# A change to a kernel

A Trainium2 kernel in raw Bass. Each change is traced through the code before it is run; then its result is given, and at the end why.

## The inputs

From the reference program:

~~~python
kernel_name = 'mk_rec_standalone_d1_rec_r8_cf6735'
_drawn_inputs = setup_inputs
def setup_inputs(seed: int=0):
    np.random.seed(seed)
    _w = jnp.asarray
    def _rec_inputs():
        import jax
        import jax.numpy as jnp
        _rk = jax.random.key(seed)
        r_sparse_embed = -0.000928989 + 1.00043 * jax.random.normal(jax.random.fold_in(_rk, 1), (512, 32, 16), jnp.float32)
        return r_sparse_embed
    r_sparse_embed = _rec_inputs()
    def _L0_rec_setup():
        import jax, jax.numpy as jnp
        import numpy as np
        NUM_FIELD = 32
        EMBED_DIM = 16
        BATCH = 256
        def _cin(x0, conv_params, split_flags):
            B, _, D = x0.shape
            x = x0
            results = []
            for (W, b), split in zip(conv_params, split_flags):
                h = x.shape[1]
                z = jnp.einsum('bhd,bmd->bhmd', x, x0).reshape(B, h * x0.shape[1], D)
                xk = jax.nn.relu(jnp.einsum('oc,bcd->bod', W, z) + b[None, :, None])
                if split:
                    half = xk.shape[1] // 2
                    x, xk = (xk[:, :half], xk[:, half:])
                else:
                    x = xk
                results.append(xk)
            return jnp.sum(jnp.concatenate(results, axis=1), axis=2)
        key = jax.random.key(seed)
        ks = jax.random.split(key, 6)
        def xavier(k, shape):
            fan_in, fan_out = (shape[1], shape[0])
            lim = np.sqrt(6.0 / (fan_in + fan_out))
            return jax.random.uniform(k, shape, jnp.float32, -lim, lim)
        sparse_embed = jax.random.normal(ks[0], (BATCH, NUM_FIELD, EMBED_DIM), jnp.float32)
        W1 = xavier(ks[1], (128, NUM_FIELD * 32))
        W2 = xavier(ks[2], (128, NUM_FIELD * 64))
        W3 = xavier(ks[3], (128, NUM_FIELD * 64))
        Wo = jax.random.normal(ks[4], (1, 256), jnp.float32) * np.sqrt(2.0 / (256 + 1))
        return {'sparse_embed': sparse_embed, 'W1': W1, 'b1': jnp.zeros((128,), jnp.float32), 'W2': W2, 'b2': jnp.zeros((128,), jnp.float32), 'W3': W3, 'b3': jnp.zeros((128,), jnp.float32), 'Wo': Wo, 'bo': jnp.zeros((1,), jnp.float32)}
    _L0_rec_all = _L0_rec_setup()
    _L0_rec_in = {k: v for k, v in _L0_rec_all.items() if k in ('W1', 'b1', 'W2', 'b2', 'W3', 'b3', 'Wo', 'bo')}
    del _L0_rec_all
    return {'r_sparse_embed': r_sparse_embed, 'L0_rec_W1': _L0_rec_in['W1'], 'L0_rec_b1': _L0_rec_in['b1'], 'L0_rec_W2': _L0_rec_in['W2'], 'L0_rec_b2': _L0_rec_in['b2'], 'L0_rec_W3': _L0_rec_in['W3'], 'L0_rec_b3': _L0_rec_in['b3'], 'L0_rec_Wo': _L0_rec_in['Wo'], 'L0_rec_bo': _L0_rec_in['bo']}
def setup_inputs(seed=0):
    import zlib
    import numpy as np
    out = dict(_drawn_inputs(seed))
    spreads = {'L0_rec_b1': (0.0, 0.1), 'L0_rec_b2': (0.0, 0.1), 'L0_rec_b3': (0.0, 0.1)}
    factors = {}
    for name, (base, spread) in spreads.items():
        noise = np.random.default_rng([zlib.crc32(name.encode()), seed]).standard_normal(out[name].shape)
        drawn = base * np.exp(spread * noise) if base else spread * noise
        out[name] = jnp.asarray(drawn.astype(out[name].dtype))
    for name, factor in factors.items():
        out[name] = (out[name] * factor).astype(out[name].dtype)
    return out
~~~

## The kernel

This version passes the check below.

~~~python
from contextlib import ExitStack
import concourse.bass as bass
from concourse import mybir
F32 = mybir.dt.float32
F32R = mybir.dt.float32r
ALU = mybir.AluOpType
ACT = mybir.ActivationFunctionType
AX_X = mybir.AxisListType.X
P = 128
Q = 32
D = 16
BATCH = 512
N = BATCH * D
CH = 512
NCHUNK = N // CH
SAMPLES = CH // D
EARLY = BATCH - SAMPLES
HALF = 64
X_HALF = {1: slice(0, HALF), 2: slice(HALF, P)}
RESULTS = {1: slice(HALF, P), 2: slice(0, HALF), 3: slice(0, P)}
GT = 4
RING = 3
SPLIT = {1: (2,), 2: (3, 3, 3, 3), 3: (3, 3, 3, 3)}
BY_DVE = {1: (1,), 2: (1, 0, 1, 0), 3: (1, 0, 1, 0)}
ZX_BANK = {0: 1, 1: 0, 3: 1, 5: 0, 7: 1}
X_TILE = {1: 2, 2: 3, 3: 3}
POOL_TILE = {1: 3, 2: 1, 3: 1}
QUARTER = {1: 1, 2: 0, 3: 0}
ROWS = 2 * Q
PARTS = 3
ZT = 4
GROUPS = {layer: len(s) for layer, s in SPLIT.items()}
PER_ITER = sum(GROUPS.values())
DVE_PER_ITER = sum(n for by_dve in BY_DVE.values() for n in by_dve)
FIRST = {1: 0, 2: GROUPS[1], 3: GROUPS[1] + GROUPS[2]}
NATIVE_GROUPS = 5
NATIVE_CUT = 2
BSLOTS = 3
XSLOTS = 2
NAT1 = GT - SPLIT[1][0]
XT = GT + 2
XQ = GT
XREP = GT + 1
LOOP = (4, NCHUNK - 2)
LAYERS = {1: (2, 1, 3), 2: (3, 1, 2)}
DIRECT = {2: (1, 1), 3: (1, 0)}
HALVED = 3
def tile_places(layer):
    native = [(g, t) for g, s in enumerate(SPLIT[layer]) for t in range(GT - s)]
    split = [(g, t) for g, s in enumerate(SPLIT[layer]) for t in range(GT - s, GT)]
    return native, split
def split_part(layer, part):
    if layer == 1:
        return slice(0, sum(SPLIT[1]))
    middle = sum(SPLIT[layer][:GROUPS[layer] // 2])
    return (slice(0, middle), slice(middle, sum(SPLIT[layer])))[part]
def layers_of(i):
    return [layer for layer in in_order(i) if exists(i - layer + 1)]
def in_order(i):
    return LAYERS.get(i, (1, 2, 3)) if isinstance(i, int) else (1, 2, 3)
def positions(i):
    return [FIRST[layer] + g for layer in in_order(i) for g in range(GROUPS[layer])]
def groups_before(i):
    if isinstance(i, int) and (i < 2 or i > NCHUNK):
        return sum(GROUPS[layer] for k in range(i) for layer in layers_of(k))
    return i * PER_ITER + (sum(GROUPS[layer] for k in range(2) for layer in layers_of(k)) - 2 * PER_ITER)
def dve_tiles_before(i):
    if isinstance(i, int) and (i < 2 or i > NCHUNK):
        return sum(by_dve for k in range(i) for *_, by_dve in dve_tiles(k))
    return i * DVE_PER_ITER + (sum(by_dve for k in range(2) for *_, by_dve in dve_tiles(k)) - 2 * DVE_PER_ITER)
def dve_tiles(i):
    order = [(layer, g) for layer in layers_of(i) for g in range(GROUPS[layer])]
    return [(layer, g, 0 if is_native(groups_before(i) + k) else BY_DVE[layer][g])
            for k, (layer, g) in enumerate(order)]
def groups_through(layer, c):
    i = c + layer - 1
    if isinstance(i, int):
        here = layers_of(i)
        return groups_before(i) + sum(GROUPS[k] for k in here[:here.index(layer) + 1])
    return groups_before(i) + FIRST[layer] + GROUPS[layer]
def is_native(q):
    return isinstance(q, int) and q < NATIVE_GROUPS
def i_is(i, number):
    return isinstance(i, int) and i == number
def exists(chunk):
    return not isinstance(chunk, int) or 0 <= chunk < NCHUNK
def steps(i):
    found, q, e = [], groups_before(i), dve_tiles_before(i)
    for layer, g, by_dve in dve_tiles(i):
        found.append((FIRST[layer] + g, layer, g, q + len(found), e))
        e = e + by_dve
    return found
def parts_of(layer, g):
    by_dve = BY_DVE[layer][g]
    return GT - SPLIT[layer][g], GT + QUARTER[layer] - by_dve, by_dve
def slot_of(i, k):
    return (groups_before(i) + k) % RING if isinstance(i, int) else k % RING
assert groups_before(2) % RING == 0 and PER_ITER % RING == 0
def iterate(engine, body, last):
    for i in range(LOOP[0]):
        body(i)
    with engine.Fori(LOOP[0], LOOP[1]) as i:
        body(i)
    for i in range(LOOP[1], last + 1):
        body(i)
def cin_kernel(nc, xt, pick, w1, w2, w3, cols, bo, out):
    with ExitStack() as ctx:
        def sb(name, shape, dt=F32):
            return ctx.enter_context(nc.sbuf_tensor(name, shape, dt))
        def sem(name):
            return ctx.enter_context(nc.semaphore(name))
        nat = {layer: len(tile_places(layer)[0]) for layer in (1, 2, 3)}
        spl = {layer: len(tile_places(layer)[1]) for layer in (1, 2, 3)}
        w1_sb = sb("w1_sb", [P, 2 * GT + 2, P])
        w_raw = {1: sb("w1_sum", [P, GT * GROUPS[1], P]), 2: sb("w2_raw", [P, GT * GROUPS[2], P]),
                 3: sb("w3_raw", [P, GT * GROUPS[3], P])}
        wh = {layer: sb(f"w{layer}_high", [P, spl[layer], P], F32R) for layer in (1, 2, 3)}
        wl = {layer: sb(f"w{layer}_low", [P, spl[layer], P], F32R) for layer in (1, 2, 3)}
        wq_raw = w1_sb[:, 2 * GT:, :]
        wq = sb("wq", [P, 2, P], F32R)
        cols_sb = sb("cols_sb", [P, 5])
        bo_sb = sb("bo_sb", [1, 1])
        shifted = sb("shifted", [P, XSLOTS * XT * CH])
        b_fac = sb("b_fac", [P, BSLOTS * 8 * CH])
        z = sb("z", [P, RING, ZT, CH])
        zh = sb("zh", [P, RING, PARTS, CH], F32R)
        zl = sb("zl", [P, RING, PARTS, CH], F32R)
        x_out = {layer: sb(f"x{layer}_sb", [P, CH]) for layer in (1, 2)}
        results12 = sb("results12", [P, CH])
        results3 = sb("results3", [P, CH])
        a_rep = {2: sb("a2_rep", [P, 2, CH]), 3: sb("a3_rep", [P, 2, CH])}
        z_fifth = results3
        pick_sb = w_raw[3][0:Q, 0:2 * GT, :]
        pooled12 = sb("pooled12", [P, BATCH + SAMPLES])
        pooled3 = sb("pooled3", [P, BATCH])
        terms = sb("terms", [P, EARLY])
        ones = sb("ones", [P, 1])
        out_sb = sb("out_sb", [1, BATCH])
        def psum(name, shape):
            return ctx.enter_context(nc.psum_tensor(name, shape, F32))
        x_ps = psum("x_ps", [P, CH])
        a_ps = psum("a_ps", [P, 2, CH])
        zx_ps = psum("zx_ps", [P, 2, CH])
        y_ps = {layer: psum(f"y{layer}_ps", [P, CH]) for layer in (1, 2, 3)}
        w1_loaded = sem("w1_loaded")
        w1_rest_loaded = sem("w1_rest_loaded")
        w_loaded = {2: (sem("w2_loaded"), sem("w2_rest_loaded")),
                    3: (sem("w3_loaded"), sem("w3_rest_loaded"))}
        cols_loaded = sem("cols_loaded")
        bo_loaded = sem("bo_loaded")
        w1_summed = sem("w1_summed")
        w1_rest_summed = sem("w1_rest_summed")
        w_rounded = {layer: sem(f"w{layer}_rounded") for layer in (1, 2, 3)}
        w_split = {layer: sem(f"w{layer}_split") for layer in (1, 2, 3)}
        wq_rounded = sem("wq_rounded")
        wq_made = sem("wq_made")
        x0_loaded = sem("x0_loaded")
        x_loaded = sem("x_loaded")
        fields_loaded = sem("fields_loaded")
        pick_loaded = sem("pick_loaded")
        b0_picked = sem("b0_picked")
        b0_made = sem("b0_made")
        b_half_loaded = {c: (sem(f"b{c}_loaded"), sem(f"b{c}_rest_loaded")) for c in range(1, HALVED)}
        b_loaded = sem("b_loaded")
        x_in_psum = sem("x_in_psum")
        a_spread = {2: (sem("a2_0_spread"), sem("a2_1_spread")),
                    3: (sem("a3_0_spread"), sem("a3_1_spread"))}
        a_in_psum = {2: (sem("a2_0_in_psum"), sem("a2_1_in_psum")),
                     3: (sem("a3_0_in_psum"), sem("a3_1_in_psum"))}
        z_native_ready = sem("z_native_ready")
        z_ready = sem("z_ready")
        zh_ready = sem("zh_ready")
        zl_ready = sem("zl_ready")
        zx_ready = sem("zx_ready")
        zxh_ready = sem("zxh_ready")
        zxl_ready = sem("zxl_ready")
        pick_banks = (zx_ps[:, 0, :], zx_ps[:, 1, :], x_ps[:], y_ps[3][:])
        z_fifth_ready = sem("z_fifth_ready")
        group_used = sem("group_used")
        x_ready = {layer: sem(f"x{layer}_ready") for layer in (1, 2)}
        results_ready = {layer: sem(f"results{layer}_ready") for layer in (1, 2, 3)}
        pooled12_done = sem("pooled12_done")
        pooled3_done = sem("pooled3_done")
        zeros_set = sem("zeros_set")
        ones_set = sem("ones_set")
        terms_made = sem("terms_made")
        last_begun = sem("last_begun")
        out_summed = sem("out_summed")
        out_ready = sem("out_ready")
        out_stored = sem("out_stored")
        LAST = (NCHUNK - 1) * ROWS * CH
        X_DMAS, B_DMAS, A_DMAS = 8, 4, (2, 3)
        def bank(layer, c):
            return y_ps[2] if layer == 3 and i_is(c, NCHUNK - 1) else y_ps[layer]
        block = ctx.enter_context(nc.Block())
        @block.sync
        def _(sp):
            def rows_of(c, first, partitions, tiles):
                run = bass.AP(xt.tensor, first * CH, partitions + tiles[:-1] + [[1, LAST + tiles[-1][1]]])
                n = bass.ds(c * (ROWS * CH), tiles[-1][1])
                return run[:, n] if len(tiles) == 1 else run[:, :, n]
            def load_x(c):
                if not isinstance(c, int) or c > 1:
                    sp.wait_ge(x_loaded, (c - 1) * (16 * X_DMAS))
                place = (c % XSLOTS) * (XT * CH)
                loaded = x0_loaded if i_is(c, 0) else x_loaded
                for r in range(P // Q):
                    sp.dma_start(shifted[Q * r:Q * r + Q, bass.ds(place, GT * CH)],
                                 rows_of(c, GT * r, [[CH, Q]], [[1, GT * CH]])).then_inc(loaded, 16)
                    if r > 0 or not i_is(c, 0):
                        load_ends(c, r, place, loaded)
            def load_ends(c, r, place, loaded):
                ends = shifted[Q * r:Q * r + Q, bass.ds(place + XQ * CH, 2 * CH)].rearrange("p (t n) -> p t n", t=2)
                sp.dma_start(ends, rows_of(c, Q // 2, [[CH, Q]], [[Q // 2 * CH, 2], [1, CH]])).then_inc(loaded, 16)
            def load_b(c, parts=None):
                if not isinstance(c, int) or c > HALVED:
                    sp.wait_ge(b_loaded, (c - HALVED) * (16 * B_DMAS))
                if not isinstance(c, int) or c >= BSLOTS:
                    sp.wait_ge(z_native_ready, groups_before(c))
                for j, end, loaded in parts or ((0, 8, b_loaded),):
                    size = (end - j) * CH
                    dst = b_fac[:, bass.ds((c % BSLOTS) * (8 * CH) + j * CH, size)]
                    for m in range(4):
                        sp.dma_start(dst[Q * m:Q * m + Q], rows_of(c, 8 * m + j, [[0, Q]], [[1, size]])
                                     ).then_inc(loaded, 16)
            def spread(layer, c, halves=(0, 1)):
                sp.wait_ge(x_ready[layer], c + 1)
                top = X_HALF[layer].start
                for k, to, rows, count in ((0, 0, 0, 2), (0, 2, 0, 2), (1, 1, 0, 2), (1, 3, 0, 1), (1, 0, 1, 1)):
                    if k in halves:
                        sp.dma_start(a_rep[layer + 1][Q * to:Q * (to + count), k, :],
                                     x_out[layer][top + Q * rows:top + Q * (rows + count), :]
                                     ).then_inc(a_spread[layer + 1][k], 16)
            def load_w(layer, w, part):
                middle = nat[layer] + split_part(layer, 0).stop
                tiles = slice(0, middle) if part == 0 else slice(middle, GT * GROUPS[layer])
                sp.dma_start(w_raw[layer][:, tiles, :], w[:, tiles, :]).then_inc(w_loaded[layer][part], 16)
            def load_b_half(c, j):
                load_b(c, ((4 * j, 4 * j + 4, b_half_loaded[c][j]),))
            load_ends(0, 0, 0, fields_loaded)
            sp.dma_start(pick_sb, pick).then_inc(pick_loaded, 16)
            load_x(0)
            sp.dma_start(w1_sb[:, 0:2 * NAT1], w1[:, 0:2 * NAT1]).then_inc(w1_loaded, 16)
            sp.dma_start(w1_sb[:, 2 * NAT1:], w1[:, 2 * NAT1:]).then_inc(w1_rest_loaded, 16)
            sp.dma_start(cols_sb[:], cols).then_inc(cols_loaded, 16)
            load_w(2, w2, 0)
            load_w(2, w2, 1)
            load_x(1)
            sp.wait_ge(b0_picked, 2 * GT)
            load_w(3, w3, 0)
            load_w(3, w3, 1)
            sp.wait_ge(x_ready[1], 1)
            load_x(2)
            load_b_half(1, 0)
            load_b_half(1, 1)
            spread(2, 0, (1,))
            load_b_half(2, 0)
            spread(1, 1)
            load_b_half(2, 1)
            load_x(3)
            sp.dma_start(bo_sb[:], bo).then_inc(bo_loaded, 16)
            def body(i):
                if i_is(i, 0) or i_is(i, 1):
                    return
                if exists(i):
                    spread(1, i)
                if exists(i + 2):
                    load_x(i + 2)
                if exists(i - 1):
                    spread(2, i - 1)
                if exists(i + 1):
                    load_b(i + 1)
            iterate(sp, body, NCHUNK)
            sp.wait_ge(out_ready, 2)
            sp.dma_start(out.rearrange("b o -> o b"), out_sb[:]).then_inc(out_stored, 16)
            sp.wait_ge(out_stored, 16)
        @block.scalar
        def _(act):
            def x_to_psum(c):
                act.wait_ge(x_loaded, c * (16 * X_DMAS))
                nc.scalar.activation(x_ps[:], shifted[:, bass.ds((c % XSLOTS) * (XT * CH) + XREP * CH, CH)], ACT.Copy
                                     ).then_inc(x_in_psum, 1)
            def a_to_psum(layer, half, c):
                if isinstance(c, int) and c < DIRECT[layer][half]:
                    act.wait_ge(x_ready[layer - 1], c + 1)
                    top = X_HALF[layer - 1].start
                    size = (HALF, Q)[half]
                    for to, row in (((0, 0), (HALF, 0)), ((Q, 0), (2 * Q, Q), (3 * Q, 0), (0, Q)))[half]:
                        copy = nc.scalar.activation(a_ps[to:to + size, half, :],
                                                    x_out[layer - 1][top + row:top + row + size, :], ACT.Copy)
                    copy.then_inc(a_in_psum[layer][half], 1)
                    return
                act.wait_ge(a_spread[layer][half], (c + 1 - DIRECT[layer][half]) * (16 * A_DMAS[half]))
                nc.scalar.activation(a_ps[:, half, :], a_rep[layer][:, half, :], ACT.Copy
                                     ).then_inc(a_in_psum[layer][half], 1)
            def x_to_sbuf(layer, c):
                act.wait_ge(group_used, groups_through(layer, c))
                if i_is(c, 0) and layer == 1:
                    act.wait_ge(cols_loaded, 16)
                x = X_HALF[layer]
                for half in range(2):
                    if isinstance(c, int) and 0 < c <= DIRECT[layer + 1][half]:
                        act.wait_ge(a_in_psum[layer + 1][half], c)
                nc.scalar.activation(x_out[layer][x, :], bank(layer, c)[x, :], ACT.Relu,
                                     bias=cols_sb[x, layer - 1:layer]).then_inc(x_ready[layer], 1)
            def results_to_sbuf(layer, c):
                results, rows = (results12, results12, results3)[layer - 1], RESULTS[layer]
                if layer == 2:
                    act.wait_ge(pooled12_done, c + 1)
                elif not isinstance(c, int) or c > 0:
                    act.wait_ge(pooled12_done if layer == 1 else pooled3_done, c)
                nc.scalar.activation(results[rows, :], bank(layer, c)[rows, :], ACT.Relu,
                                     bias=cols_sb[rows, layer - 1:layer]).then_inc(results_ready[layer], 1)
            def y_to_sbuf(layer, c):
                if layer < 3:
                    x_to_sbuf(layer, c)
                else:
                    act.wait_ge(group_used, groups_through(layer, c))
                results_to_sbuf(layer, c)
            def b_from_psum(half):
                for j in range(GT * half, GT * half + GT):
                    act.wait_ge(b0_picked, j + 1)
                    nc.scalar.activation(b_fac[:, j * CH:(j + 1) * CH], pick_banks[j % GT], ACT.Copy
                                         ).then_inc(b0_made, 1)
            def round_w(layer, part):
                if layer > 1:
                    act.wait_ge(w_loaded[layer][part], 16)
                tiles = split_part(layer, part)
                nc.scalar.activation(wh[layer][:, tiles, :], w_raw[layer][:, nat[layer]:, :][:, tiles, :], ACT.Copy
                                     ).then_inc(w_rounded[layer], 1)
            b_from_psum(0)
            act.wait_ge(w1_rest_summed, 1)
            nc.scalar.activation(wq[:], wq_raw, ACT.Copy).then_inc(wq_rounded, 1)
            round_w(1, 0)
            round_w(2, 0)
            round_w(2, 1)
            def body(i):
                here = {step[0]: (step, k) for k, step in enumerate(steps(i))}
                for pos in positions(i):
                    if pos in here and not is_native(here[pos][0][3]):
                        (pos, layer, g, q, e), k = here[pos]
                        slot, (native, end, by_dve) = slot_of(i, k), parts_of(layer, g)
                        act.wait_ge(z_ready, q + 1)
                        nc.scalar.activation(zh[:, slot, 0:end - native, :], z[:, slot, native:end, :], ACT.Copy
                                             ).then_inc(zh_ready, 1)
                        if by_dve:
                            act.wait_ge(zx_ready, e + 1)
                            nc.scalar.activation(zh[:, slot, end - native, :], zx_ps[:, ZX_BANK[pos], :], ACT.Copy
                                                 ).then_inc(zxh_ready, 1)
                    if i_is(i, 0):
                        if pos == 0:
                            x_to_sbuf(1, 0)
                            a_to_psum(2, 0, 0)
                            b_from_psum(1)
                            a_to_psum(2, 1, 0)
                            results_to_sbuf(1, 0)
                        continue
                    if i_is(i, 1):
                        if pos == 3:
                            round_w(3, 0)
                        if pos == 4:
                            act.wait_ge(b0_made, 2 * GT)
                            x_to_psum(1)
                            round_w(3, 1)
                        if pos == 0:
                            x_to_sbuf(2, 0)
                            a_to_psum(3, 0, 0)
                        continue
                    if i_is(i, 2):
                        if pos == 6:
                            a_to_psum(3, 1, 0)
                            results_to_sbuf(2, 0)
                            y_to_sbuf(1, 1)
                        if pos == 7:
                            a_to_psum(2, 0, 1)
                            x_to_psum(2)
                        if pos == 0:
                            a_to_psum(2, 1, 1)
                        if pos == 2:
                            y_to_sbuf(1, 2)
                        if pos == 4:
                            a_to_psum(2, 0, 2)
                            x_to_psum(3)
                        continue
                    if pos == 0 and i_is(i, NCHUNK):
                        act.wait_ge(z_native_ready, groups_before(i))
                    if pos == 0 and exists(i - 1):
                        a_to_psum(2, 1, i - 1)
                    if pos == 1 and i_is(i, 3):
                        y_to_sbuf(2, 1)
                    if pos == 3 and exists(i - 2):
                        a_to_psum(3, 0, i - 2)
                    if pos == 5 and exists(i - 2):
                        a_to_psum(3, 1, i - 2)
                    if pos == (6 if i_is(i, NCHUNK + 1) else 3) and exists(i - 3):
                        y_to_sbuf(3, i - 3)
                    if pos == 4 and exists(i):
                        y_to_sbuf(1, i)
                    if pos == 5 and exists(i + 1):
                        x_to_psum(i + 1)
                    if pos == 7 and exists(i):
                        a_to_psum(2, 0, i)
                    if pos == (6 if i_is(i, NCHUNK) else 7) and exists(i - 1):
                        y_to_sbuf(2, i - 1)
            iterate(act, body, NCHUNK + 2)
        @block.gpsimd
        def _(pool):
            nc.gpsimd.memset(ones[:], 1.0).then_inc(ones_set, 1)
            nc.gpsimd.memset(pooled3[:], 0.0).then_inc(zeros_set, 1)
            pool.wait_ge(w1_rest_loaded, 16)
            nc.gpsimd.tensor_tensor(w_raw[1][:, NAT1:, :], w1_sb[:, 2 * NAT1:GT + NAT1, :],
                                    w1_sb[:, GT + NAT1:2 * GT, :], ALU.add).then_inc(w1_rest_summed, 1)
            def split_w(layer, part):
                pool.wait_ge(w_rounded[layer], part + 1)
                tiles = split_part(layer, part)
                nc.gpsimd.tensor_tensor(wl[layer][:, tiles, :], w_raw[layer][:, nat[layer]:, :][:, tiles, :],
                                        wh[layer][:, tiles, :].bitcast(F32), ALU.subtract).then_inc(w_split[layer], 1)
            split_w(2, 0)
            split_w(2, 1)
            def body(i):
                for k, (pos, layer, g, q, e) in enumerate(steps(i)):
                    if i_is(i, 1) and pos == 4:
                        split_w(3, 0)
                        split_w(3, 1)
                    if is_native(q):
                        continue
                    slot, (native, end, by_dve) = slot_of(i, k), parts_of(layer, g)
                    pool.wait_ge(zh_ready, q - NATIVE_GROUPS + 1)
                    nc.gpsimd.tensor_tensor(zl[:, slot, 0:end - native, :], z[:, slot, native:end, :],
                                            zh[:, slot, 0:end - native, :].bitcast(F32), ALU.subtract
                                            ).then_inc(zl_ready, 1)
            iterate(pool, body, NCHUNK + 1)
        @block.vector
        def _(dve):
            def pool_dims(results, pooled, rows, block):
                return nc.vector.tensor_reduce(pooled[rows, bass.ds(block * SAMPLES, SAMPLES)],
                                               results[rows, :].rearrange("p (b d) -> p b d", d=D),
                                               AX_X, ALU.add)
            def pool12(i):
                if exists(i):
                    dve.wait_ge(results_ready[1], i + 1)
                if exists(i - 1):
                    dve.wait_ge(results_ready[2], i)
                rows = RESULTS[1] if i_is(i, 0) else RESULTS[2] if i_is(i, NCHUNK) else slice(0, P)
                pool_dims(results12, pooled12, rows, i).then_inc(pooled12_done, 1)
            def early_samples():
                dve.wait_ge(cols_loaded, 16)
                dve.wait_ge(pooled3_done, NCHUNK - 1)
                nc.vector.tensor_scalar(terms[:], pooled3[:, 0:EARLY], cols_sb[:, 4:5], None, ALU.mult
                                        ).then_inc(terms_made, 1)
                dve.wait_ge(pooled12_done, NCHUNK + 1)
                dve.wait_ge(terms_made, 1)
                for rows, first in ((RESULTS[1], 0), (RESULTS[2], SAMPLES)):
                    nc.vector.scalar_tensor_tensor(terms[rows, :], pooled12[rows, first:first + EARLY],
                                                   cols_sb[rows, 3:4], terms[rows, :], ALU.mult, ALU.add
                                                   ).then_inc(terms_made, 1)
            def pool3(c):
                dve.wait_ge(results_ready[3], c + 1)
                pool_dims(results3, pooled3, RESULTS[3], c).then_inc(pooled3_done, 1)
            def multiply(dst, factor, others):
                return nc.vector.tensor_tensor(dst, factor.unsqueeze(1).to_broadcast(list(dst.shape)), others,
                                               ALU.mult)
            def product(i, step, k):
                pos, layer, g, q, e = step
                c, slot, (native, end, by_dve) = i - (layer - 1), slot_of(i, k), parts_of(layer, g)
                if layer == 1:
                    others = shifted[:, bass.ds((c % XSLOTS) * (XT * CH), XT * CH)
                                     ].rearrange("p (t n) -> p t n", t=XT)
                    if is_native(q):
                        factor = others[:, XREP, :]
                        dve.wait_ge(fields_loaded, 16)
                        dve.wait_ge(x0_loaded, 16 * (X_DMAS - 1))
                    else:
                        factor = x_ps[:]
                        dve.wait_ge(x_in_psum, c)
                        dve.wait_ge(x_loaded, c * (16 * X_DMAS))
                else:
                    half, j = divmod(g, GROUPS[layer] // 2)
                    others = b_fac[:, bass.ds((c % BSLOTS) * (8 * CH) + GT * j * CH, GT * CH)
                                   ].rearrange("p (j n) -> p j n", j=GT)
                    if layer == 2 and i_is(c, 0):
                        dve.wait_ge(b0_made, GT * (j + 1))
                    elif layer == 2 and isinstance(c, int) and c < HALVED:
                        dve.wait_ge(b_half_loaded[c][j], 16 * B_DMAS)
                    elif layer == 2 and g == 0:
                        dve.wait_ge(b_loaded, (c - HALVED + 1) * (16 * B_DMAS))
                    factor = a_ps[:, half, :]
                    dve.wait_ge(a_in_psum[layer][half], c + 1)
                if not isinstance(q, int) or q >= RING:
                    dve.wait_ge(group_used, q - (RING - 1))
                if is_native(q):
                    multiply(z[:, slot, 0:NATIVE_CUT, :], factor, others[:, 0:NATIVE_CUT, :]
                             ).then_inc(z_native_ready, 1)
                    if i_is(i, 0):
                        dve.wait_ge(w1_loaded, 16)
                        nc.vector.tensor_tensor(w_raw[1][:, 0:NAT1, :], w1_sb[:, 0:NAT1, :],
                                                w1_sb[:, NAT1:2 * NAT1, :], ALU.add).then_inc(w1_summed, 1)
                    multiply(z[:, slot, NATIVE_CUT:, :], factor, others[:, NATIVE_CUT:GT, :]).then_inc(z_ready, 1)
                    if layer == 1:
                        multiply(z_fifth[:].unsqueeze(1), factor, others[:, XQ:XQ + 1, :]).then_inc(z_fifth_ready, 1)
                    return
                pool = POOL_TILE[layer] if by_dve else native
                multiply(z[:, slot, native:end, :], factor, others[:, pool:pool + end - native, :]).then_inc(z_ready, 1)
                if by_dve:
                    done = e - 1 if pos == 1 else e
                    if not isinstance(e, int) or done > 0:
                        dve.wait_ge(zxl_ready, done)
                    bank = ZX_BANK[pos]
                    multiply(zx_ps[:, bank:bank + 1, :], factor, others[:, X_TILE[layer]:X_TILE[layer] + 1, :]
                             ).then_inc(zx_ready, 1)
                multiply(z[:, slot, 0:native, :], factor, others[:, 0:native, :]).then_inc(z_native_ready, 1)
            def subtract(i, step, k):
                pos, layer, g, q, e = step
                slot, (native, end, by_dve) = slot_of(i, k), parts_of(layer, g)
                dve.wait_ge(zxh_ready, e + 1)
                nc.vector.tensor_tensor(zl[:, slot, end - native, :], zx_ps[:, ZX_BANK[pos], :],
                                        zh[:, slot, end - native, :].bitcast(F32), ALU.subtract
                                        ).then_inc(zxl_ready, 1)
            def body(i):
                here = {s[0]: (s, k) for k, s in enumerate(steps(i))}
                before = None
                for pos in positions(i):
                    if pos in here:
                        product(i, *here[pos])
                    if before in here and before in ZX_BANK and not is_native(here[before][0][3]):
                        subtract(i, *here[before])
                    before = pos
                    if i_is(i, 0):
                        if pos == 0:
                            dve.wait_ge(wq_rounded, 1)
                            nc.vector.tensor_tensor(wq[Q:2 * Q, 0, :], wq_raw[Q:2 * Q, 0, :],
                                                    wq[Q:2 * Q, 0, :].bitcast(F32), ALU.subtract).then_inc(wq_made, 1)
                            dve.wait_ge(w_rounded[1], 1)
                            nc.vector.tensor_tensor(wl[1][:], w_raw[1][:, nat[1]:, :], wh[1][:].bitcast(F32),
                                                    ALU.subtract).then_inc(w_split[1], 1)
                        continue
                    if i_is(i, 1):
                        if pos == 4:
                            pool12(0)
                        if pos == 0:
                            subtract(i, *here[0])
                            break
                        continue
                    if i_is(i, 2):
                        if pos == 8:
                            pool12(1)
                        continue
                    if pos == (4 if i_is(i, 3) else 1) and exists(i - 2):
                        pool12(i - 1)
                    if pos == (7 if i_is(i, NCHUNK + 1) else 5) and exists(i - 3):
                        pool3(i - 3)
                    if pos == 8 and i_is(i, NCHUNK + 1):
                        early_samples()
            iterate(dve, body, NCHUNK + 2)
            dve.wait_ge(out_summed, 1)
            dve.wait_ge(bo_loaded, 16)
            nc.vector.tensor_scalar(out_sb[:, 0:EARLY], y_ps[1][0:1, 0:EARLY], bo_sb[0:1, 0:1], None, ALU.add
                                    ).then_inc(out_ready, 1)
            dve.wait_ge(out_summed, 2)
            nc.vector.tensor_scalar(out_sb[:, EARLY:], y_ps[3][0:1, 0:SAMPLES], bo_sb[0:1, 0:1], None, ALU.add
                                    ).then_inc(out_ready, 1)
        @block.tensor
        def _(pe):
            def dot(column, rows, part, first, start=False, stop=False):
                return nc.tensor.matmul(y_ps[3][0:1, 0:SAMPLES], cols_sb[rows, column:column + 1],
                                        part[rows, first:first + SAMPLES], start=start, stop=stop)
            def pick_b(half):
                for j in range(GT * half, GT * half + GT):
                    if half:
                        pe.wait_ge(b0_made, j - GT + 1)
                    nc.tensor.matmul(pick_banks[j % GT], pick_sb[:, j, :], shifted[0:Q, XREP * CH:(XREP + 1) * CH],
                                     start=True, stop=True).then_inc(b0_picked, 1)
            pe.wait_ge(zeros_set, 1)
            for _ in range(2):
                nc.tensor.matmul(y_ps[2][:], pooled3[:, 0:P], pooled3[:], start=True, stop=True)
            pe.wait_ge(fields_loaded, 16)
            pe.wait_ge(pick_loaded, 16)
            pick_b(0)
            def body(i):
                if i_is(i, 1):
                    pick_b(1)
                for k, (pos, layer, g, q, e) in enumerate(steps(i)):
                    c, slot, (native, end, by_dve) = i - (layer - 1), slot_of(i, k), parts_of(layer, g)
                    y = bank(layer, c)[:]
                    if g == 0 and layer == 3 and i_is(c, NCHUNK - 1):
                        pe.wait_ge(results_ready[2], NCHUNK)
                    elif g == 0 and (not isinstance(c, int) or c > 0):
                        pe.wait_ge(results_ready[layer], c)
                    natives, splits = tile_places(layer)
                    if is_native(q):
                        if layer == 1:
                            pe.wait_ge(w1_summed, 1)
                        else:
                            pe.wait_ge(w_loaded[layer][g // 2], 16)
                        pe.wait_ge(z_native_ready, q + 1)
                        for t in range(GT):
                            if t == NATIVE_CUT:
                                if layer == 1:
                                    pe.wait_ge(w1_rest_summed, 1)
                                pe.wait_ge(z_ready, q + 1)
                            weights = w_raw[layer][:, (natives + splits).index((g, t)), :]
                            mm = nc.tensor.matmul(y, weights, z[:, slot, t, :], start=(g == 0 and t == 0),
                                                  stop=(layer == 2 and g == GROUPS[2] - 1 and t == GT - 1))
                        if layer == 1:
                            pe.wait_ge(z_fifth_ready, c + 1)
                            mm = nc.tensor.matmul(y, wq_raw[:, 1, :], z_fifth[:], start=False, stop=True)
                        mm.then_inc(group_used, 1)
                        continue
                    if i_is(i, 1) and layer == 1:
                        pe.wait_ge(w_split[1], 1)
                        pe.wait_ge(wq_made, 1)
                    if layer == 2 and i_is(i, 2) and g == 0:
                        pe.wait_ge(w_split[2], 2)
                    if layer == 3 and i_is(i, 2) and g in (0, 2):
                        pe.wait_ge(w_split[3], g // 2 + 1)
                    by_pool = end - native - QUARTER[layer]
                    pool = POOL_TILE[layer] if by_dve else native
                    places = [(t, splits.index((g, pool + t))) for t in range(by_pool)]
                    x_part = end - native
                    x_weights = splits.index((g, X_TILE[layer])) if by_dve else None
                    pe.wait_ge(zh_ready, q - NATIVE_GROUPS + 1)
                    for t, w in places:
                        nc.tensor.matmul(y, wh[layer][:, w, :], zh[:, slot, t, :],
                                         start=(g == 0 and t == 0), stop=False)
                        nc.tensor.matmul(y, wl[layer][:, w, :], zh[:, slot, t, :], start=False, stop=False)
                    if layer == 1:
                        nc.tensor.matmul(y, wq[:, 0, :], zh[:, slot, by_pool, :], start=False, stop=False)
                    if by_dve:
                        pe.wait_ge(zxh_ready, e + 1)
                        for weights in (wh, wl):
                            nc.tensor.matmul(y, weights[layer][:, x_weights, :], zh[:, slot, x_part, :],
                                             start=False, stop=False)
                    pe.wait_ge(z_native_ready, q + 1)
                    for t in range(native):
                        nc.tensor.matmul(y, w_raw[layer][:, natives.index((g, t)), :], z[:, slot, t, :],
                                         start=False, stop=False)
                    last = g == GROUPS[layer] - 1
                    pe.wait_ge(zl_ready, q - NATIVE_GROUPS + 1)
                    for t, w in places:
                        end_here = last and not by_dve and not QUARTER[layer] and t == by_pool - 1
                        mm = nc.tensor.matmul(y, wh[layer][:, w, :], zl[:, slot, t, :], start=False, stop=end_here)
                    if layer == 1:
                        mm = nc.tensor.matmul(y, wq[:, 1, :], zl[:, slot, by_pool, :], start=False,
                                              stop=(last and not by_dve))
                    if by_dve:
                        pe.wait_ge(zxl_ready, e + 1)
                        mm = nc.tensor.matmul(y, wh[layer][:, x_weights, :], zl[:, slot, x_part, :],
                                              start=False, stop=last)
                    mm.then_inc(group_used, 1)
            iterate(pe, body, NCHUNK + 1)
            pe.wait_ge(pooled12_done, NCHUNK + 1)
            pe.wait_ge(results_ready[3], NCHUNK - 1)
            dot(3, RESULTS[1], pooled12, EARLY, start=True).then_inc(last_begun, 1)
            pe.wait_ge(ones_set, 1)
            pe.wait_ge(terms_made, 3)
            nc.tensor.matmul(y_ps[1][0:1, 0:EARLY], ones[:], terms[:], start=True, stop=True).then_inc(out_summed, 1)
            pe.wait_ge(last_begun, 1)
            dot(3, RESULTS[2], pooled12, EARLY + SAMPLES)
            pe.wait_ge(pooled3_done, NCHUNK)
            dot(4, RESULTS[3], pooled3, EARLY, stop=True).then_inc(out_summed, 1)
def tiles_on_host(w, layer):
    native, split = tile_places(layer)
    return w[:, [g * GT + t for g, t in native + split], :]
def kernel(r_sparse_embed, L0_rec_W1, L0_rec_b1, L0_rec_W2, L0_rec_b2, L0_rec_W3, L0_rec_b3,
           L0_rec_Wo, L0_rec_bo):
    import numpy as np
    import concourse.bacc as bacc
    from concourse.bass_utils import run_bass_kernel_spmd as run
    x = np.asarray(r_sparse_embed).reshape(NCHUNK, SAMPLES, Q, D).transpose(0, 2, 1, 3).reshape(NCHUNK, Q, CH)
    roll = np.r_[HALF:P, 0:HALF]
    W1 = np.asarray(L0_rec_W1).reshape(P, Q, Q)
    h = np.arange(Q)[None, :, None]
    shift = (np.arange(4)[None, None, :] + 4 * np.arange(4)[:, None, None])
    w1a = W1[:, h, (h + shift) % Q].transpose(1, 2, 3, 0).reshape(P, 4, P)
    w1b = W1[:, (h + shift) % Q, h].transpose(1, 2, 3, 0).reshape(P, 4, P)
    k = np.arange(Q)
    w1q = np.stack([np.tile(W1[:, k, (k + Q // 2) % Q].T, (4, 1))] * 2, axis=1)
    w1b[:Q, 0], w1q[2 * Q:, 0], w1q[Q:, 1] = 0, 0, 0
    def blocks(W, layer):
        w = np.asarray(W).reshape(P, 2, Q, 4, 8).transpose(3, 2, 1, 4, 0)
        w = np.stack([w[m][:, ::-1] if m % 2 else w[m] for m in range(4)])
        return tiles_on_host(w.reshape(P, 16, P), layer)
    Wo = np.asarray(L0_rec_Wo)[0]
    arrays = {
        "xt": np.concatenate([x, x], axis=1),
        "pick": np.repeat(np.eye(Q, dtype=x.dtype).reshape(Q, 4, 8).transpose(0, 2, 1), Q, axis=2),
        "w1": np.concatenate([w1a[:, :NAT1], w1b[:, :NAT1], w1a[:, NAT1:], w1b[:, NAT1:], w1q], axis=1),
        "w2": blocks(np.asarray(L0_rec_W2)[roll], 2), "w3": blocks(L0_rec_W3, 3),
        "cols": np.stack([np.asarray(L0_rec_b1), np.asarray(L0_rec_b2)[roll], np.asarray(L0_rec_b3),
                          Wo[:P][roll], Wo[P:]], axis=1),
        "bo": np.asarray(L0_rec_bo).reshape(1, 1),
    }
    arrays = {f"{n}_dram": np.ascontiguousarray(a) for n, a in arrays.items()}
    nc = bacc.Bacc("TRN2", target_bir_lowering=False, num_devices=1)
    args = [nc.dram_tensor(n, a.shape, F32, kind="ExternalInput").ap() for n, a in arrays.items()]
    args.append(nc.dram_tensor("out_dram", (BATCH, 1), F32, kind="ExternalOutput").ap())
    cin_kernel(nc, *args)
    return run(nc, [arrays], core_ids=[0]).results[0]["out_dram"]
~~~

## The check

Each version is built for the chip and then run in the instruction-level simulator with its race detector on. The run must end, and the outputs must be finite and agree with the reference within bounds. A version can fail by a data race, a semaphore race, a deadlock, NaN or inf, wrong values, a read of memory that it has not written, or a refusal by the build. The simulator fills memory that was never written with NaN and refuses most reads of bytes that still belong to an earlier tile. The race detector takes semaphore waits and drains, with what follows from them, as order. Queue order serves between TensorE's matmuls and transposes, except in the row-tile case below; on another engine it does not order a compute instruction's write after an earlier compute instruction's read, whatever the distance. It also counts as data races, when nothing orders them, two engines on one PSUM bank and 32-partition quadrant, reads included; two matmuls from different row tiles of one tiling mode into one bank and quadrant; and two Pool instructions in which different Q7 cores both read or both write the same 16 partitions, the cores being counted from each operand's start partition. A wait on an engine's compute instruction covers its earlier compute instructions. Most reads of SBUF or PSUM bytes last written under another tensor's name are refused, padding included.

## Change 1, to the kernel above

~~~diff
--- before.py
+++ after.py
@@ -33,7 +33,7 @@
 PER_ITER = sum(GROUPS.values())
 DVE_PER_ITER = sum(n for by_dve in BY_DVE.values() for n in by_dve)
 FIRST = {1: 0, 2: GROUPS[1], 3: GROUPS[1] + GROUPS[2]}
-NATIVE_GROUPS = 5
+NATIVE = (0, 1, 2, 3, 4, 6, 7, 8, 9)
 NATIVE_CUT = 2
 BSLOTS = 3
 XSLOTS = 2
@@ -79,7 +79,9 @@
         return groups_before(i) + sum(GROUPS[k] for k in here[:here.index(layer) + 1])
     return groups_before(i) + FIRST[layer] + GROUPS[layer]
 def is_native(q):
-    return isinstance(q, int) and q < NATIVE_GROUPS
+    return isinstance(q, int) and q in NATIVE
+def splits_before(q):
+    return q - sum(n < q for n in NATIVE) if isinstance(q, int) else q - len(NATIVE)
 def i_is(i, number):
     return isinstance(i, int) and i == number
 def exists(chunk):
@@ -372,6 +374,7 @@
                             results_to_sbuf(2, 0)
                             y_to_sbuf(1, 1)
                         if pos == 7:
+                            act.wait_ge(z_ready, groups_before(2) + 2)
                             a_to_psum(2, 0, 1)
                             x_to_psum(2)
                         if pos == 0:
@@ -425,7 +428,7 @@
                     if is_native(q):
                         continue
                     slot, (native, end, by_dve) = slot_of(i, k), parts_of(layer, g)
-                    pool.wait_ge(zh_ready, q - NATIVE_GROUPS + 1)
+                    pool.wait_ge(zh_ready, splits_before(q) + 1)
                     nc.gpsimd.tensor_tensor(zl[:, slot, 0:end - native, :], z[:, slot, native:end, :],
                                             zh[:, slot, 0:end - native, :].bitcast(F32), ALU.subtract
                                             ).then_inc(zl_ready, 1)
@@ -600,7 +603,7 @@
                                 pe.wait_ge(z_ready, q + 1)
                             weights = w_raw[layer][:, (natives + splits).index((g, t)), :]
                             mm = nc.tensor.matmul(y, weights, z[:, slot, t, :], start=(g == 0 and t == 0),
-                                                  stop=(layer == 2 and g == GROUPS[2] - 1 and t == GT - 1))
+                                                  stop=(layer > 1 and g == GROUPS[layer] - 1 and t == GT - 1))
                         if layer == 1:
                             pe.wait_ge(z_fifth_ready, c + 1)
                             mm = nc.tensor.matmul(y, wq_raw[:, 1, :], z_fifth[:], start=False, stop=True)
@@ -611,14 +614,14 @@
                         pe.wait_ge(wq_made, 1)
                     if layer == 2 and i_is(i, 2) and g == 0:
                         pe.wait_ge(w_split[2], 2)
-                    if layer == 3 and i_is(i, 2) and g in (0, 2):
-                        pe.wait_ge(w_split[3], g // 2 + 1)
+                    if layer == 3 and i_is(i, 3) and g == 0:
+                        pe.wait_ge(w_split[3], 2)
                     by_pool = end - native - QUARTER[layer]
                     pool = POOL_TILE[layer] if by_dve else native
                     places = [(t, splits.index((g, pool + t))) for t in range(by_pool)]
                     x_part = end - native
                     x_weights = splits.index((g, X_TILE[layer])) if by_dve else None
-                    pe.wait_ge(zh_ready, q - NATIVE_GROUPS + 1)
+                    pe.wait_ge(zh_ready, splits_before(q) + 1)
                     for t, w in places:
                         nc.tensor.matmul(y, wh[layer][:, w, :], zh[:, slot, t, :],
                                          start=(g == 0 and t == 0), stop=False)
@@ -635,7 +638,7 @@
                         nc.tensor.matmul(y, w_raw[layer][:, natives.index((g, t)), :], z[:, slot, t, :],
                                          start=False, stop=False)
                     last = g == GROUPS[layer] - 1
-                    pe.wait_ge(zl_ready, q - NATIVE_GROUPS + 1)
+                    pe.wait_ge(zl_ready, splits_before(q) + 1)
                     for t, w in places:
                         end_here = last and not by_dve and not QUARTER[layer] and t == by_pool - 1
                         mm = nc.tensor.matmul(y, wh[layer][:, w, :], zl[:, slot, t, :], start=False, stop=end_here)
~~~

### Trace

1. The hunks in order:
 - `NATIVE_GROUPS = 5` becomes `NATIVE = (0,1,2,3,4,6,7,8,9)`.
 - `is_native` tests membership, and `splits_before(q)` is new; both feed slots, counts and semaphore targets.
 - ACT gains `act.wait_ge(z_ready, groups_before(2) + 2)` at i=2, pos 7, ahead of writes to `a_ps` half 0 and `x_ps`.
 - Pool's `zh_ready` target uses `splits_before`.
 - PE's native `stop` covers layer 3.
 - PE's `w_split[3]` wait moves from i=2 to i=3.
 - PE's `zh_ready` and `zl_ready` targets use `splits_before`.

2. Group numbering. i=0 holds q=0 (layer 1, c=0). i=1 has order (2,1,3): q=1..4 are layer 2, c=0, and q=5 is layer 1, c=1. `groups_before(2)` = 6. i=2 has order (3,1,2): q=6..9 are layer 3, c=0; q=10 is layer 1, c=2; q=11..14 are layer 2, c=1. The newly native groups are therefore all of layer 3 for chunk 0, while q=5 stays split.

3. Do the `zh_ready` and `zl_ready` targets match their increments? Both rise once per split group. q=5 gives 5-5+1 = 1. q=10 gives 10-9+1 = 2. q=15 gives 7, and the splits through q=15 are 5 and 10..15, which is seven. In the loop `q - len(NATIVE)` gives the same. These counts agree.

4. Are the native layer 3 weights present? PE waits `w_loaded[layer][g // 2]`. For layer 3, `nat` is 4 and the first part loads tiles 0:10, which are the four natives and the six split tiles of g=0,1. The second loads 10:16, for g=2,3. The index `(natives + splits).index((g, t))` follows that layout, so g//2 selects the right load. `pick_sb` aliases the same tensor `w_raw[3]`, and its reads end before `sp.wait_ge(b0_picked, 2 * GT)` releases the load.

5. Is the `a_ps` overwrite ordered without ACT's old waits on layer 3 products? Half 0 is read by q=6,7 on DVE. The added wait is `z_ready` >= 8. A native group increments `z_ready` on its last `multiply` from `factor`, one per group, so 8 means q=7 has finished. Half 1 is read by q=8,9. `a_to_psum(2, 1, 1)` runs at pos 0 after the q=10 copy, which waited `z_ready` >= 11. The earlier `a_to_psum(3, 1, 0)` at pos 6 follows ACT's q=5 copy with `z_ready` >= 6, past q=3,4. All three overwrites are ordered.

6. Does `y_ps[3]`, also a pick bank, get written by q=6 too early? PE waits `z_native_ready` >= 7, and DVE reaches q=3 only after `dve.wait_ge(b0_made, GT * (j + 1))` with j=1, thus 8. The ACT reads of the bank are then complete. The start flag sits on g=0, t=0 and the new stop on g=3, t=3, closing the group.

7. Moved `w_split[3]` wait: the first use of `wl[3]` is now layer 3, c=1, at i=3, where PE waits for 2. Pool performs both `split_w(3, ...)` at i=1, pos 4, after ACT's two roundings at i=1. Nothing there is early.

8. The remaining numbering is the DVE tile index e, which also depends on `is_native` through `dve_tiles`. Is it still consistent? `DVE_PER_ITER` = 1+2+2 = 5. `dve_tiles_before(i)` sums real values only for i<2 or i>NCHUNK; otherwise it returns `i * DVE_PER_ITER + (sum over k<2) - 2 * DVE_PER_ITER`. That sum is 0 for i=0 plus 1 for i=1 (q=5), so 1. Hence e at the start of i=2 is 10+1-10 = 1, and at the start of i=3 it is 15+1-10 = 6.

9. What really happens in i=2? `dve_tiles` sets by_dve to 0 for q=6..9, so only q=10, q=11 and q=13 make a DVE tile: e=1,2,3. The true count after i=2 is 4, not 6. In the earlier version layer 3's two tiles made it 1+5 = 6, matching the formula. The diff does not alter `dve_tiles_before`, so a gap of 2 opens at i=3.

10. Consequence at i=3, pos 0 (layer 1, c=3, q=15, by_dve=1). DVE does the `z_ready` multiply, then `done = e - 1 if pos == 1 else e`, with pos 0, so done = 6, and runs `dve.wait_ge(zxl_ready, done)`. The only increment of `zxl_ready` is in DVE's own `subtract`, once for each DVE tile: q=5 at the end of i=1, then q=10, q=11, q=13 in i=2. At most 4 can have occurred, since each further one follows this wait on the same queue. No other engine can raise it. DVE stops there.

11. Could the targets inside i=2 block sooner? q=10: done=1, met by q=5's subtract. q=11 at pos 1: done = 2-1 = 1. q=13 at pos 3: done = 3, and by then q=5, q=10 and q=11 have been subtracted (the last after pos 2). ACT's `zx_ready` targets e+1 are 2, 3, 4, all reached. So i=2 runs through and the hang is at i=3.

12. What do the others do? ACT at i=3, pos 0 copies `zh`, then waits `zx_ready` >= 7 with only 4 made, and stops too. PE waits `zxh_ready` >= 7 for q=15 and cannot proceed. SP stalls afterwards on `x_ready[1]` or later targets, and never sees `out_ready`. The cycle is closed on every schedule. It sits in semaphore values at run time, in waits the builder emits as plain numbers.

13. Weighing: the new overwrites of `a_ps`, the native weights and the moved wait all close on named lines, leaving no earlier race. The stale count in `dve_tiles_before` is certain on every schedule, with `zxl_ready` needing 6 while only 4 can arrive. The forecast is a hang at the start of iteration 3.

Verdict before the run: it deadlocks (chance of passing: 3 in 100).

### Result

The version deadlocked.

~~~text
DeadlockException: Deadlock detected!
simulate(): machine quiescent with 37 timeline(s) still parked — deadlock:
  core 0 I-1047: parked on SemWait { wait: SyncWait { sync_type: semaphore, id: 144, ant_name: Some("zxl_ready"), wait_mode: sem_ge_imm, wait_value: Some(6), wait_reg: None }, receive_overhead_ns: 7 }
  core 0 I-139: parked on SemWait { wait: SyncWait { sync_type: semaphore, id: 148, ant_name: Some("x2_ready"), wait_mode: sem_ge_imm, wait_value: Some(2), wait_reg: None }, receive_overhead_ns: 0 }
  core 0 I-1723: parked on SemWait { wait: SyncWait { sync_type: semaphore, id: 143, ant_name: Some("zxh_ready"), wait_mode: sem_ge_imm, wait_value: Some(7), wait_reg: None }, receive_overhead_ns: 29 }
[cut]
~~~

## Trying a fix

Steps 8 to 10 found this fault. The message's `zxl_ready` wait for 6 is DVE's at q=15, where only 4 can arrive; PE's `zxh_ready` 7 is step 12's e+1, and SP's `x2_ready` 2 follows. A repair must count iteration 2's real tiles.

~~~diff
--- before.py
+++ after.py
@@ -66,7 +66,7 @@
     return i * PER_ITER + (sum(GROUPS[layer] for k in range(2) for layer in layers_of(k)) - 2 * PER_ITER)
 def dve_tiles_before(i):
-    if isinstance(i, int) and (i < 2 or i > NCHUNK):
+    if isinstance(i, int) and (i < 3 or i > NCHUNK):
         return sum(by_dve for k in range(i) for *_, by_dve in dve_tiles(k))
-    return i * DVE_PER_ITER + (sum(by_dve for k in range(2) for *_, by_dve in dve_tiles(k)) - 2 * DVE_PER_ITER)
+    return i * DVE_PER_ITER + (sum(by_dve for k in range(3) for *_, by_dve in dve_tiles(k)) - 3 * DVE_PER_ITER)
 def dve_tiles(i):
     order = [(layer, g) for layer in layers_of(i) for g in range(GROUPS[layer])]
~~~

The base is now 1 at i=2, 4 at i=3 and 5i-11 in the loop, giving 69 at i=16, equal to 4+13*5. DVE's target at q=15 becomes 4, already reached, and the ACT and PE targets follow the same e. `groups_before` needs no such shift, since native groups still count as groups. The remaining risk is a race at the unexecuted handoffs after iteration 2; the waits on `z_ready`, `group_used` and `z_native_ready` appear to cover the reused banks and slots. Chance of passing: 88 in 100.

The patched version passed the check.

The run confirms the new count: DVE passes q=15 and every later target is met with no race reported (the patched version was not run on a chip). The patch cures the fault. It changes only the numbers waited for, adds no wait and gives up no overlap or part of the change. `groups_before` needs no mending. The two edited lines were not tested apart.

## Why change 1 failed

The deciding rule, from the code, is that a wait target may not exceed the increments that can arrive without the work queued behind that wait. In the passing kernel native groups ended at q=4, before i=2, so the iterations that `dve_tiles_before` counted as full really were full.

A chip would hang too (not run): the Trainium skill's page on debugging hangs lists unsatisfiable semaphore waits as a cause.

The trace in hindsight. Steps 8 to 10 decided it and hold.

Step 12 is loose on one point: "SP stalls afterwards on `x_ready[1]` or later targets". The stall is not on `x_ready[1]`: the parked SP wait is on `x2_ready`, from `spread(2, i - 1)` at i=2; `x_ready[1]` had already reached 3 through `y_to_sbuf(1, 2)` in i=2.

Step 1 is also wrong that `is_native` and `splits_before` both feed slots: `slot_of` uses `groups_before` alone, and `splits_before` feeds only the `zh_ready` and `zl_ready` targets. Step 5's sentence on `z_ready` in a native group holds for layers 2 and 3, which is all it needs; q=0 multiplies `z_fifth` from `factor` after it.

The patched version keeps the `a_ps` overwrites, the native layer 3 weights and the moved `w_split[3]` wait, so the conclusions of steps 4 to 7 stand in the simulator. The run showed no second fault.

To carry over. When a change exempts further groups from a kind of work, recount every closed-form prefix count that assumes a full iteration, and compare it with the real increments at the first iteration after the exempted one.
